# A change to a kernel

A Trainium2 kernel in Tile for eight cores. Each change is traced through the code before it is run; then its result is given, and at the end why.

## The inputs

From the reference program:

~~~python
kernel_name = 'mk_sandwich_d1_jaxref_r8_2fe901'
~~~

The reference program's inputs, by name, type and shape, before any split over the cores:

~~~text
L0_attn_x: bfloat16 [1, 2048, 128]
L0_attn_Wq: bfloat16 [128, 128]
L0_attn_Wk: bfloat16 [128, 128]
L0_attn_Wv: bfloat16 [128, 128]
L0_attn_gq: bfloat16 [8]
L0_attn_gk: bfloat16 [8]
L0_attn_Wo: bfloat16 [128, 128]
L0_attn_bo: bfloat16 [128]
L0_attn_ln_w: bfloat16 [128]
L0_attn_ln_b: bfloat16 [128]
L0_ffn_ln_gamma: bfloat16 [128]
L0_ffn_ln_beta: bfloat16 [128]
L0_ffn_router_w: bfloat16 [128, 8]
L0_ffn_gate_up_w: bfloat16 [8, 128, 1024]
L0_ffn_down_w: bfloat16 [8, 512, 128]
L0_ffn_shared_gate_up_w: bfloat16 [128, 256]
L0_ffn_shared_down_w: bfloat16 [128, 128]
~~~

## The kernel

This version passes the check below.

~~~python
import math
import numpy as np
import concourse.bass as bass
import concourse.tile as tile
from concourse import mybir
F32 = mybir.dt.float32
BF16 = mybir.dt.bfloat16
F16 = mybir.dt.float16
ACT = mybir.ActivationFunctionType
ALU = mybir.AluOpType
AX = mybir.AxisListType
NCORES = 8
D = 128
H = 16
HD = 8
TOK = 256
NT = TOK // 128
THRESH = 0.29514
SHARP = 15.0
EPS = 1e-5
E = 8
F = 512
FC = F // 128
SIG10 = 1.0 / (1.0 + math.exp(-10.0))
SIGM10 = 1.0 / (1.0 + math.exp(10.0))
ALL = [list(range(NCORES))]
GROUPS = [(0, 0), (0, 64), (1, 0), (1, 64)]
M = 64
HPM = 128 // M
def input_shard_spec():
    return {"L0_attn_x": (None, ("core_a", "core_b", "hbm"), None)}
def kernel(tc, ins, outs):
    nc = tc.nc
    out = outs[0]
    pid = nc.vector.partition_id()
    NG = len(GROUPS)
    eye = np.eye(128, dtype=np.float16)
    hm = np.zeros((128, H, 32), np.float16)
    for p in range(128):
        hm[p, p // HD, :] = 1.0
    rep = np.zeros((128, 128), np.float16)
    for p in range(128):
        rep[p % HD, p] = 1.0
    iot = np.tile(np.arange(E, dtype=np.float16), (128, 1))
    cen = (np.eye(128) - 1.0 / 128.0).astype(np.float16)
    eye_d = nc.inline_tensor(eye, name="eye_table")
    c16_d = nc.inline_tensor(np.concatenate([rep, hm.reshape(128, -1), iot, cen], axis=1), name="c16_table")
    pos = np.zeros((128, HPM), np.float32)
    for p in range(128):
        pos[p, (p // HD) % HPM] = 1.0
    c32 = np.concatenate([pos, np.full((128, 1), math.sqrt(EPS * D)), np.eye(128)[:, :2], np.ones((128, M))], axis=1).astype(np.float32)
    c32_d = nc.inline_tensor(c32, name="c32_table")
    with (
        tc.sbuf_pool(name="const", bufs=1) as cst,
        tc.sbuf_pool(name="work", bufs=2) as wk,
        tc.sbuf_pool(name="sig", bufs=7) as sgp,
        tc.psum_pool(name="ps_s", bufs=3) as ps_s,
        tc.psum_pool(name="ps_m", bufs=1) as ps_m,
        tc.sbuf_pool(name="gath", bufs=1) as gp,
        tc.manual_schedule(engines={mybir.EngineType.PE, mybir.EngineType.Activation, mybir.EngineType.DVE, mybir.EngineType.Pool}),
    ):
        x_sb = cst.tile([128, NT, D], BF16, name="x_sb")
        nc.sync.dma_start(out=x_sb[:], in_=ins["L0_attn_x"][0].rearrange("(n p) d -> p n d", p=128))
        ident = cst.tile([128, 128], F16, name="ident")
        nc.scalar.dma_start(out=ident[:], in_=eye_d[:])
        wall = cst.tile([128, 3, D], BF16, name="wall")
        nc.sync.dma_start(out=wall[:, 1, :], in_=ins["L0_attn_Wk"][:, :])
        nc.scalar.dma_start(out=wall[:, 0, :], in_=ins["L0_attn_Wq"][:, :])
        lnwb = cst.tile([128, 2], BF16, name="lnwb")
        nc.sync.dma_start(out=lnwb[:, 0:1], in_=ins["L0_attn_ln_w"][:].rearrange("(p o) -> p o", o=1))
        nc.sync.dma_start(out=lnwb[:, 1:2], in_=ins["L0_attn_ln_b"][:].rearrange("(p o) -> p o", o=1))
        consts = cst.tile([128, 256 + H * 32 + E], F16, name="consts")
        nc.sync.dma_start(out=consts[:], in_=c16_d[:])
        nc.sync.dma_start(out=wall[:, 2, :], in_=ins["L0_attn_Wv"][:, :])
        rep_t = consts[0:HD, 0:128]
        hmask = consts[:, 128 : 128 + H * 32].rearrange("p (h q) -> p h q", h=H)
        iota = consts[:, 128 + H * 32 : 128 + H * 32 + E]
        cen_t = consts[:, 128 + H * 32 + E :]
        g8 = cst.tile([HD, 2], BF16, name="g8")
        nc.gpsimd.dma_start(out=g8[:, 0:1], in_=ins["L0_attn_gq"][:].rearrange("(p o) -> p o", o=1))
        nc.gpsimd.dma_start(out=g8[:, 1:2], in_=ins["L0_attn_gk"][:].rearrange("(p o) -> p o", o=1))
        mhalf = cst.tile([128, 1], F32, name="mhalf")
        nc.gpsimd.memset(mhalf[:], -0.5)
        ones = cst.tile([128, 512], F16, name="ones")
        nc.vector.memset(ones[:], 1.0)
        mine = gp.tile([128, 2 * TOK], F16, name="mine")
        every = gp.tile([128, NCORES, 2 * TOK], F16, name="every")
        fin = gp.tile([128, NT, D], BF16, name="fin")
        evs = [gp.tile([M, NCORES, D], BF16, name=f"ev{g}") for g, (n, p0) in enumerate(GROUPS)]
        ccm = tc.collective(replica_groups=ALL, shared_outs=[every[:]] + [e[:] for e in evs], sems=1 + NG)
        cc = ccm.__enter__()
        warm = wk.tile([128, 1], F32, name="warm")
        nc.scalar.activation(out=warm[:], in_=ones[:, 0:1], func=ACT.Sqrt)
        idle_ps = ps_m.tile([128, 512], F32, name="idle_ps", tag="acc")
        def keep_warm(k, ps=None):
            for _ in range(k):
                nc.tensor.matmul(idle_ps[:] if ps is None else ps, lhsT=ones[:, 0:128], rhs=ones[:], start=True, stop=True, skip_group_check=True)
        keep_warm(7)
        st = wk.tile([128, NT, 6], F32, name="st")
        mv = cst.tile([128, NT, 2], F32, name="mv")
        xch = wk.tile([128, NT, D], F16, name="xch")
        for n in range(NT):
            nc.vector.bn_stats(out=st[:, n, :], in_=x_sb[:, n, :])
        for n in range(NT):
            nc.vector.bn_aggr(out=mv[:, n, :], in_=st[:, n, :])
        va = wk.tile([128, 2, NT], F32, name="va")
        nc.vector.tensor_scalar(out=va[:, 1, :], in0=mv[:, :, 1], scalar1=1.0 + EPS, scalar2=EPS * EPS, op0=ALU.mult, op1=ALU.add)
        nc.vector.tensor_scalar(out=va[:, 0, :], in0=mv[:, :, 1], scalar1=EPS, scalar2=None, op0=ALU.add)
        sd = wk.tile([128, 2, NT], F32, name="sd")
        nc.scalar.activation(out=sd[:], in_=va[:], func=ACT.Sqrt)
        rs = cst.tile([128, 2, NT], F32, name="rs")
        nc.vector.reciprocal(out=rs[:], in_=sd[:])
        for n in range(NT):
            nc.vector.tensor_scalar(out=xch[:, n, :], in0=x_sb[:, n, :], scalar1=mv[:, n, 0:1], scalar2=rs[:, 1, n : n + 1], op0=ALU.subtract, op1=ALU.mult)
        rv = wk.tile([128, NT], F32, name="rv")
        nc.vector.tensor_tensor(out=rv[:], in0=rs[:, 0, :], in1=sd[:, 1, :], op=ALU.mult)
        xT_ps = ps_s.tile([128, NT, 128], F16, name="xT_ps", tag="s")
        xT = wk.tile([128, NT, 128], F16, name="xT")
        xTs = wk.tile([128, NT, 128], F16, name="xTs")
        for n in range(NT):
            nc.tensor.transpose(xT_ps[:, n, :], xch[:, n, :], ident[:])
        keep_warm(1)
        for n in range(NT):
            nc.vector.tensor_scalar(out=xTs[:, n, :], in0=xT_ps[:, n, :], scalar1=lnwb[:, 0:1], scalar2=lnwb[:, 1:2], op0=ALU.mult, op1=ALU.add)
        nc.scalar.copy(out=xT[:], in_=xT_ps[:])
        qk_ps = ps_s.tile([128, NT, 512], F32, name="qk_ps", tag="s")
        for n in range(NT):
            nc.tensor.matmul(qk_ps[:, n, 0 : 2 * D], lhsT=xTs[:, n, :], rhs=wall[:, 0:2, :], start=True, stop=True)
        vg_ps = ps_s.tile([128, 2, 512], F32, name="vg_ps", tag="s")
        for n in range(NT):
            nc.tensor.matmul(vg_ps[:, 0, n * D : (n + 1) * D], lhsT=xT[:, n, :], rhs=wall[:, 2, :], start=True, stop=True)
        nc.tensor.matmul(vg_ps[:, 0, NT * D : NT * D + 2], lhsT=rep_t, rhs=g8[:], start=True, stop=True)
        gcol = cst.tile([128, 2], F32, name="gcol")
        keep_warm(4)
        qT = cst.tile([128, TOK], F16, name="qT")
        sq = wk.tile([128, NT, 2 * H, HD], F32, name="sq")
        ss = wk.tile([128, NT, 2 * H], F32, name="ss")
        nrm = wk.tile([128, NT, 2 * H], F32, name="nrm")
        rn = wk.tile([128, NT, 2 * H], F32, name="rn")
        qkh = wk.tile([128, NT, 2 * H, HD], F16, name="qkh")
        dummy = wk.tile([128, 1], F32, name="dummy")
        qmg = [cst.tile([128, H, M], F16, name=f"qm{g}") for g, (n, p0) in enumerate(GROUPS)]
        def make_qm(g, h0, h1):
            n, p0 = GROUPS[g]
            m = M
            a = m // 32
            nc.vector.tensor_tensor(
                out=qmg[g][:, h0:h1, :].rearrange("p h (a q) -> p h a q", q=32),
                in0=qT[:, n * 128 + p0 : n * 128 + p0 + m].rearrange("p (o a q) -> p o a q", o=1, q=32).to_broadcast([128, h1 - h0, a, 32]),
                in1=hmask[:, h0:h1, :].unsqueeze(2).to_broadcast([128, h1 - h0, a, 32]),
                op=ALU.mult,
            )
        v_sb = wk.tile([128, NT, D], F32, name="v_sb")
        bd = cst.tile([128, 2, H, HD], F16, name="bd")
        def l2_scale(n):
            nc.vector.scalar_tensor_tensor(
                out=qkh[:, n],
                in0=rn[:, n, :].unsqueeze(2).to_broadcast([128, 2 * H, HD]),
                scalar=1e12,
                in1=qk_ps[:, n, 0 : 2 * D].rearrange("p (h d) -> p h d", d=HD),
                op0=ALU.min,
                op1=ALU.mult,
            )
        def l2_transpose(n):
            qkT_ps = (ps_s if n else ps_m).tile([128, 2, 128], F16, name="qkT_ps", tag="s" if n else "m")
            for t in (0, 1):
                nc.tensor.transpose(qkT_ps[:, t, :], qkh[:, n, t * H : (t + 1) * H, :].rearrange("p h d -> p (h d)"), ident[:])
            return qkT_ps
        def l2_copy(n, qkT_ps):
            nc.vector.tensor_copy(out=qT[:, n * 128 : (n + 1) * 128], in_=qkT_ps[:, 0, :])
            nc.vector.tensor_copy(out=mine[:, n * 128 : (n + 1) * 128], in_=qkT_ps[:, 1, :])
        for n in range(NT):
            nc.scalar.activation(out=sq[:, n].rearrange("p a b -> p (a b)"), in_=qk_ps[:, n, 0 : 2 * D], func=ACT.Square)
            nc.vector.tensor_reduce(out=ss[:, n, :], in_=sq[:, n], axis=AX.X, op=ALU.add)
        nc.scalar.copy(out=gcol[:], in_=vg_ps[:, 0, NT * D : NT * D + 2])
        for n in range(NT):
            nc.scalar.activation(out=nrm[:, n, :], in_=ss[:, n, :], func=ACT.Sqrt)
        nc.scalar.activation(out=dummy[:], in_=nrm[:, NT - 1, 0:1], func=ACT.Sigmoid)
        for n in range(NT):
            nc.vector.reciprocal(out=rn[:, n, :], in_=nrm[:, n, :])
            l2_scale(n)
        t_ps = [l2_transpose(n) for n in range(NT)]
        keep_warm(2)
        l2_copy(0, t_ps[0])
        make_qm(0, 0, 8)
        make_qm(0, 8, 16)
        l2_copy(1, t_ps[1])
        make_qm(1, 0, 8)
        make_qm(1, 8, 16)
        for n in range(NT):
            nc.scalar.activation(out=v_sb[:, n, :], in_=vg_ps[:, 0, n * D : (n + 1) * D], func=ACT.Copy, scale=rv[:, n : n + 1])
        for t in (1, 0):
            nc.gpsimd.tensor_scalar(out=bd[:, t], in0=hmask[:, :, 0:HD], scalar1=gcol[:, t : t + 1], scalar2=None, op0=ALU.mult)
        flags = {"started": False}
        accs = {}
        kv = [mine] + [None] * (NCORES - 1)
        def unit_list(g, js):
            m = M
            kts = [(j, n) for j in js for n in range(NT)]
            cols = [(j, n, c) for j, n in kts for c in range(0, H * m, 512)]
            return [(g, cols[i : i + 2]) for i in range(0, len(cols), 2)]
        def emit_s(u):
            g, cols = u
            ps = ps_s.tile([128, 2, 512], F32, name="s_ps", tag="s")
            q = qmg[g][:].rearrange("p h q -> p (h q)")
            for k, (j, n, c) in enumerate(cols):
                nc.tensor.matmul(ps[:, k, :], lhsT=kv[j][:, n * 128 : (n + 1) * 128], rhs=q[:, c : c + 512], start=True, stop=True)
            return ps
        def emit_sig(ps):
            sg = sgp.tile([128, 2, 512], F16, name="sg")
            nc.scalar.activation(out=sg[:], in_=ps[:], func=ACT.Sigmoid, bias=-SHARP * THRESH, scale=SHARP)
            return sg
        def emit_av(u, sg):
            g, cols = u
            m = M
            w = HD * (128 // m)
            acc = accs["acc"]
            for k, (j, n, c) in enumerate(cols):
                for b in range(4):
                    i = c // 128 + b
                    nc.tensor.matmul(
                        acc[:, g, i * w : (i + 1) * w],
                        lhsT=sg[:, k, b * 128 : (b + 1) * 128],
                        rhs=kv[j][:, TOK + n * 128 + i * w : TOK + n * 128 + (i + 1) * w],
                        start=not flags["started"],
                        stop=True,
                        skip_group_check=True,
                    )
                    flags["started"] = True
        EARLY = 4
        sched = []
        for g in range(EARLY):
            sched += [(u, False) for u in unit_list(g, [0])]
        NEARLY = len(sched)
        for g in range(NG):
            us = unit_list(g, range(0 if g >= EARLY else 1, NCORES))
            sched += [(u, i == len(us) - 1) for i, u in enumerate(us)]
        pend = []
        def push_s(i):
            u, last = sched[i]
            pend.append((u, emit_sig(emit_s(u)), last))
        push_s(0)
        push_s(1)
        for n in range(NT):
            nc.tensor.matmul(vg_ps[:, 1, n * D : (n + 1) * D], lhsT=mine[:, n * 128 : (n + 1) * 128], rhs=bd[:, 1].rearrange("p h d -> p (h d)"), start=True, stop=True)
        nc.vector.tensor_tensor(out=mine[:, TOK:], in0=vg_ps[:, 1, 0 : NT * D], in1=v_sb[:].rearrange("p n d -> p (n d)"), op=ALU.mult)
        inc = cc.remote_dma_broadcast_einops(every[:], mine[:], remote_sem=cc.sems[0], repeat="R p f -> S p R f")
        cc.wait_inc(cc.sems[0], inc, acquire=[every[:]])
        accs["acc"] = ps_m.tile([128, NG, D], F32, name="acc", tag="acc")
        make_qm(2, 0, H)
        make_qm(3, 0, H)
        for i in range(2, NEARLY):
            push_s(i)
            if len(pend) > 3:
                pu, psg, pl = pend.pop(0)
                emit_av(pu, psg)
        last_copy = None
        for j in range(1, NCORES):
            t = cst.tile([128, 2 * TOK], F16, name=f"kv{j}")
            last_copy = nc.vector.tensor_copy(out=t[:], in_=every[:, bass.ds((pid + j) % NCORES, 1), :].rearrange("p o f -> p (o f)"))
            kv[j] = t
        def later(d):
            tc.add_manual_dep(d.ins, last_copy.ins.name, mybir.DependencyInfo(mybir.DependencyClass.Sync, mybir.DependencyReason.DATA), reason="after the gather")
        def load(shape, src, name, dt=BF16):
            t = cst.tile(shape, dt, name=name)
            later(nc.sync.dma_start(out=t[:], in_=src))
            return t
        wo = load([128, D], ins["L0_attn_Wo"][:, :], "wo")
        c32_t = load([128, HPM + 3 + M], c32_d[:], "c32", F32)
        bob = load([128, D], ins["L0_attn_bo"][:].partition_broadcast(128), "bob")
        gbb = cst.tile([128, 2], BF16, name="gbb")
        later(nc.sync.dma_start(out=gbb[:, 0:1], in_=ins["L0_ffn_ln_gamma"][:].rearrange("(p o) -> p o", o=1)))
        later(nc.sync.dma_start(out=gbb[:, 1:2], in_=ins["L0_ffn_ln_beta"][:].rearrange("(p o) -> p o", o=1)))
        rw = load([128, E], ins["L0_ffn_router_w"][:, :], "rw")
        sgu = load([128, 256], ins["L0_ffn_shared_gate_up_w"][:, :], "sgu")
        sdn = load([128, D], ins["L0_ffn_shared_down_w"][:, :], "sdn")
        guw = cst.tile([128, E, 2 * F], BF16, name="guw")
        dnw = cst.tile([128, E, FC, D], BF16, name="dnw")
        for e in range(E):
            later(nc.sync.dma_start(out=guw[:, e, :], in_=ins["L0_ffn_gate_up_w"][e]))
            later(nc.sync.dma_start(out=dnw[:, e, :, :], in_=ins["L0_ffn_down_w"][e].rearrange("(c p) d -> p c d", p=128)))
        gMg = []
        xc = cst.tile([128, NT, D], F32, name="xc")
        var1 = cst.tile([128, NT], F32, name="var1")
        boc = cst.tile([128, D + 1], F32, name="boc")
        woc = cst.tile([128, D], F16, name="woc")
        bo16 = cst.tile([2, D + 1], F16, name="bo16")
        acc = accs["acc"]
        todo = []
        TO = {
            ("PE", "DVE"): 0.2, ("PE", "ACT"): 0.2, ("ACT", "PE"): 0.18, ("ACT", "DVE"): 0.15, ("DVE", "PE"): 0.16, ("DVE", "ACT"): 0.14,
            ("DVE", "DVE"): 0.12, ("POOL", "DVE"): 0.08, ("ACT", "POOL"): 0.05, ("ACT", "ACT"): 0.05,
        }
        now = {"crit": False}
        class Tile:
            def __init__(self):
                self.readers = []
                self.t = None
        class Op:
            def __init__(self, eng, dur, prio, fn, deps=(), ring=None, bank=None, reads=(), acc=None, reserve=0, after=0.0, kind=None):
                self.eng, self.dur, self.prio, self.fn = eng, dur, prio, fn
                self.deps = list(deps)
                self.ring, self.bank, self.acc, self.reserve, self.after, self.kind = ring, bank, acc, reserve, after, kind
                self.start, self.end, self.crit = None, None, now["crit"]
                for t in reads:
                    t.readers.append(self)
                todo.append(self)
        class Done:
            def __init__(self, eng, end):
                self.eng, self.end, self.start = eng, end, end
        def T(*args, **kw):
            return wk.tile(*args, bufs=1, **kw)
        def f_xc():
            for n in range(NT):
                nc.vector.tensor_scalar(out=xc[:, n, :], in0=x_sb[:, n, :], scalar1=mv[:, n, 0:1], scalar2=None, op0=ALU.subtract)
            nc.vector.tensor_scalar(out=var1[:], in0=mv[:, :, 1], scalar1=1.0 + EPS, scalar2=1.0 + EPS + EPS * EPS, op0=ALU.mult, op1=ALU.add)
        def f_wo():
            wom = wk.tile([128, 2], F32, name="wom")
            nc.vector.tensor_reduce(out=wom[:, 0:1], in_=wo[:], axis=AX.X, op=ALU.add)
            nc.vector.tensor_reduce(out=wom[:, 1:2], in_=bob[:], axis=AX.X, op=ALU.add)
            nc.vector.tensor_scalar(out=wom[:], in0=wom[:], scalar1=1.0 / D, scalar2=None, op0=ALU.mult)
            nc.vector.tensor_scalar(out=woc[:], in0=wo[:], scalar1=wom[:, 0:1], scalar2=None, op0=ALU.subtract)
            nc.vector.tensor_scalar(out=boc[:, 0:D], in0=bob[:], scalar1=wom[:, 1:2], scalar2=None, op0=ALU.subtract)
            nc.vector.tensor_copy(out=boc[:, D:], in_=c32_t[:, HPM : HPM + 1])
        def f_bo():
            nc.vector.tensor_copy(out=bo16[:], in_=boc[0:2])
            bo32 = wk.tile([2, D + 1], F32, name="bo32")
            nc.vector.tensor_tensor(out=bo32[:], in0=boc[0:2], in1=bo16[:], op=ALU.subtract)
            nc.vector.tensor_scalar(out=bo32[:], in0=bo32[:], scalar1=c32_t[0:2, HPM + 2 : HPM + 3], scalar2=None, op0=ALU.mult)
            nc.vector.scalar_tensor_tensor(out=bo16[:], in0=bo16[:], scalar=c32_t[0:2, HPM + 1 : HPM + 2], in1=bo32[:], op0=ALU.mult, op1=ALU.add)
        o_xc = Op("DVE", 0.5, 5, f_xc)
        o_wo = Op("DVE", 1.3, 5, f_wo, after=4.5)
        o_bo = Op("DVE", 1.2, 5, f_bo, [o_wo])
        def gate_ops(g):
            n, p0 = GROUPS[g]
            b, v = Tile(), {}
            def mm():
                v["ps"] = ps_m.tile([128, M], F32, name="gt_ps", tag="m")
                nc.tensor.matmul(v["ps"][:], lhsT=bd[:, 0].rearrange("p h d -> p (h d)"), rhs=qT[:, n * 128 + p0 : n * 128 + p0 + M], start=True, stop=True)
            def mask():
                gM = cst.tile([128, HPM, M], F32, name=f"gM{g}")
                for hh in range(HPM):
                    nc.vector.tensor_scalar(out=gM[:, hh, :], in0=v["ps"][:], scalar1=c32_t[:, hh : hh + 1], scalar2=None, op0=ALU.mult)
                gMs[g] = gM
            gMs = gM_of
            o = Op("PE", 0.05, 4, mm, [o_bo], bank=b)
            return Op("DVE", 0.4, 5, mask, [o], reads=[b])
        gM_of = {}
        o_gM = [gate_ops(g) for g in range(NG)]
        o_s, o_sig, o_av, last_av = [], [], [], {}
        st = {}
        def unit_ops(i):
            u, last = sched[i]
            r = Tile()
            def fs():
                st["s", i] = emit_s(u)
            def fsig():
                st["g", i] = emit_sig(st.pop(("s", i)))
            o_s.append(Op("PE", 0.53, 1.5, fs, o_s[-1:], ring=r, kind="S"))
            deps = [o_s[-1]] + o_sig[-1:]
            if len(o_sig) + len(pend) >= 7:
                deps.append(o_av[len(o_sig) + len(pend) - 7])
            o_sig.append(Op("ACT", 0.904, 3, fsig, deps, reads=[r], kind="sig"))
            o_av.append(Op("PE", 0.2, 5, lambda: emit_av(u, st.pop(("g", i))), [o_sig[-1], o_av[-1]], acc="w", reserve=int(last), kind="av"))
            if last:
                last_av[u[0]] = o_av[-1]
        for k, (u, sg, last) in enumerate(pend):
            o_av.append(Op("PE", 0.2, 5, lambda u=u, sg=sg: emit_av(u, sg), [Done("ACT", 0.3 + 0.904 * k)] + o_av[-1:], acc="w", kind="av"))
        for i in range(NEARLY, len(sched)):
            unit_ops(i)
        be = 128 // M
        batches = [[E]] + [list(range(i, i + be)) for i in range(0, E, be)]
        NB = len(batches)
        ws = [len(es) * (FC if es[0] < E else 1) * M for es in batches]
        def rest(g):
            tail = now["crit"] = g == NG - 1
            n, p0 = GROUPS[g]
            m = M
            P = slice(p0, p0 + m)
            pc = -0.5 - 0.05 * g
            pm = 3.0 + 0.3 * g if g >= NG - 1 else 0.55
            v = {}
            def f_cg():
                v["cg"] = T([128, D], F16, name="cg", tag=f"cg{g}")
                nc.vector.tensor_copy(out=v["cg"][:], in_=acc[:, g, :])
                nc.vector.memset(acc[:, g, 0:m], 0.0)
            def f_cT():
                v["cT_ps"] = ps_m.tile([128, 128], F16, name="cT_ps", tag="m")
                nc.tensor.transpose(v["cT_ps"][:], v["cg"][:], ident[:])
            def f_gm():
                v["cT"] = T([128, HPM, m], F16, name="cT", tag=f"cT{g}")
                nc.vector.tensor_tensor(out=v["cT"][:], in0=v["cT_ps"][:].rearrange("p (a b) -> p a b", a=HPM), in1=gM_of[g][:], op=ALU.mult)
            def f_amm():
                v["s"] = T([128, 2], F32, name="s12", tag=f"s12{g}")
                v["junk"] = T([128, 2, D + 1], F32, name="junk", tag=f"junk{g}")
                a_ps = v["a"] = v["a_ps"] = ps_m.tile([128, D + 1], F32, name="a_ps", tag="m")
                if tail:
                    nc.tensor.matmul(a_ps[P, :], lhsT=ones[0:2, 0:m], rhs=bo16[:], start=True, stop=False)
                for hh in range(HPM):
                    nc.tensor.matmul(a_ps[P, 0:D], lhsT=v["cT"][:, hh, :], rhs=woc[:], start=hh == 0 and not tail, stop=hh == HPM - 1)
            def f_a():
                a = v["a"] = T([128, D + 1], F32, name="a", tag=f"a{g}")
                nc.gpsimd.memset(a[P, D:], math.sqrt(EPS * D))
                nc.vector.tensor_tensor(out=a[P, 0:D], in0=v["a_ps"][P, 0:D], in1=boc[P, 0:D], op=ALU.add)
            def f_s1():
                a, s = v["a"], v["s"]
                if tail:
                    nc.scalar.activation(out=v["junk"][P, 0], in_=a[P], func=ACT.Square, scale=1.0 / math.sqrt(D), accum_out=s[P, 0:1])
                else:
                    nc.vector.scalar_tensor_tensor(out=v["junk"][P, 0], in0=a[P], scalar=1.0 / D, in1=a[P], op0=ALU.mult, op1=ALU.mult, accum_out=s[P, 0:1])
            def f_s2():
                nc.vector.scalar_tensor_tensor(
                    out=v["junk"][P, 1, 0:D], in0=v["a"][P, 0:D], scalar=2.0 * (1.0 + EPS) / D, in1=xc[P, n, :], op0=ALU.mult, op1=ALU.mult, accum_out=v["s"][P, 1:2]
                )
            def f_r1():
                v["r1"] = T([128, 1], F32, name="r1", tag=f"r1{g}")
                nc.gpsimd.tensor_tensor(out=v["r1"][P], in0=v["s"][P, 0:1], in1=mhalf[P], op=ALU.pow)
            def f_v2():
                r1 = v["r1"]
                v2 = v["v2"] = T([128, 2], F32, name="v2", tag=f"v2{g}")
                nc.vector.scalar_tensor_tensor(out=v2[P, 0:1], in0=r1[P], scalar=-EPS * (1.0 + EPS), in1=v["s"][P, 1:2], op0=ALU.mult, op1=ALU.add)
                nc.vector.scalar_tensor_tensor(out=v2[P, 1:2], in0=v2[P, 0:1], scalar=r1[P], in1=var1[P, n : n + 1], op0=ALU.mult, op1=ALU.add)
            def f_r2():
                v["r2"] = T([128, 1], F32, name="r2", tag=f"r2{g}")
                nc.gpsimd.tensor_tensor(out=v["r2"][P], in0=v["v2"][P, 1:2], in1=mhalf[P], op=ALU.pow)
            def f_x1c():
                v["x1c"] = T([128, D], F32, name="x1c", tag=f"x1c{g}")
                nc.vector.scalar_tensor_tensor(out=v["x1c"][P], in0=v["a"][P, 0:D], scalar=v["r1"][P], in1=xc[P, n, :], op0=ALU.mult, op1=ALU.add)
            def f_xb():
                v["xb"] = T([128, D], F16, name="xb", tag=f"xb{g}")
                nc.vector.tensor_scalar(out=v["xb"][P], in0=v["x1c"][P], scalar1=v["r2"][P], scalar2=None, op0=ALU.mult)
            def f_bTmm():
                v["bT_ps"] = ps_m.tile([128, 128], F16, name="bT_ps", tag="m")
                nc.tensor.transpose(v["bT_ps"][:, :m], v["xb"][P], ident[P, p0 : p0 + m])
            def f_bT():
                v["bT"] = T([128, 128], F16, name="bT", tag=f"bT{g}")
                nc.vector.tensor_scalar(out=v["bT"][:, :m], in0=v["bT_ps"][:, :m], scalar1=gbb[:, 0:1], scalar2=gbb[:, 1:2], op0=ALU.mult, op1=ALU.add)
            def f_l():
                l_ps = ps_m.tile([128, 256], F32, name="l_ps", tag="m")
                v["l_ps"] = l_ps[:, 0:E]
                nc.tensor.matmul(v["l_ps"][P], lhsT=v["bT"][:, :m], rhs=rw[:], start=True, stop=True)
                gu = v["shared"] = l_ps[:, 128:256].rearrange("p (a q) -> p a q", a=2)
                gus[0] = (gu[:, 0, :], gu[:, 1, :])
                for i in range(2):
                    nc.tensor.matmul(gu[:, i, :], lhsT=sgu[:, i * 128 : (i + 1) * 128], rhs=v["bT"][:, :m], start=True, stop=True)
            def f_mx():
                v["mx"] = T([128, 8], F32, name="mx", tag=f"mx{g}")
                nc.vector.max(out=v["mx"][P], in_=v["l_ps"][P])
            def f_ix():
                ix = T([128, 8], mybir.dt.uint32, name="ix", tag=f"ix{g}")
                nc.vector.max_index(out=ix[P], in_max=v["mx"][P], in_values=v["l_ps"][P])
                e12 = v["e12"] = T([128, 3, E], F32, name="e12", tag=f"e12{g}")
                nc.vector.tensor_tensor(
                    out=e12[P, 0:2], in0=iota[P].unsqueeze(1).to_broadcast([m, 2, E]), in1=ix[P, 0:2].unsqueeze(2).to_broadcast([m, 2, E]), op=ALU.is_equal
                )
                nc.vector.tensor_tensor(out=e12[P, 2], in0=e12[P, 0], in1=e12[P, 1], op=ALU.subtract)
            def f_w2():
                mx = v["mx"]
                w2 = v["w2"] = T([128, 1], F32, name="w2", tag=f"w2{g}")
                nc.scalar.activation(out=w2[P], in_=mx[P, 1:2], func=ACT.Sigmoid, bias=mx[P, 0:1], scale=-1.0)
            def f_cm():
                v["comb"] = T([128, E], F16, name="comb", tag=f"comb{g}")
                e12 = v["e12"]
                nc.vector.scalar_tensor_tensor(out=v["comb"][P], in0=e12[P, 2], scalar=v["w2"][P], in1=e12[P, 1], op0=ALU.mult, op1=ALU.add)
            def f_cb():
                cb = v["cb"] = ps_m.tile([128, 512], F32, name="cb", tag="m")
                for e in range(E):
                    nc.tensor.matmul(
                        cb[:, e * m : (e + 1) * m], lhsT=v["comb"][P, e : e + 1].to_broadcast([m, 128]), rhs=ident[P, p0 : p0 + m], start=True, stop=True
                    )
            e0 = E // 2 if tail else 0
            def f_cbs():
                v["cbs"] = T([128, e0, m], F16, name="cbs")
                nc.scalar.copy(out=v["cbs"][:].rearrange("p e q -> p (e q)"), in_=v["cb"][:, : e0 * m])
            def f_combT():
                v["combT"] = T([128, E, m], F16, name="bTc", tag=f"bTc{g}")
                nc.vector.tensor_tensor(
                    out=v["combT"][:, e0:],
                    in0=v["cb"][:, e0 * m : E * m].rearrange("p (e q) -> p e q", q=m),
                    in1=v["bT"][:, :m].rearrange("p (o q) -> p o q", o=1).to_broadcast([128, E - e0, m]),
                    op=ALU.mult,
                )
            gus, gks, gcs, ps, sgs, hs = {}, {}, {}, {}, {}, {}
            bk = [Tile() for _ in range(6)]
            cg = Op("DVE", 0.28, 0, f_cg, [last_av[g]], acc="r", reserve=-1)
            cT = Op("PE", 0.07, 1, f_cT, [cg], bank=bk[0])
            gm = Op("DVE", 0.2, pc, f_gm, [cT, o_gM[g]], reads=[bk[0]])
            amm = Op("PE", 0.25 if tail else 0.13, 1, f_amm, [gm], bank=bk[1])
            a = amm if tail else Op("DVE", 0.2, pc, f_a, [amm], reads=[bk[1]])
            s1 = Op("ACT" if tail else "DVE", 0.25 if tail else 0.2, pc, f_s1, [a, amm], reads=[bk[1]] if tail else [])
            s2 = Op("DVE", 0.2, pc, f_s2, [a, amm] + ([s1] if tail else []), reads=[bk[1]] if tail else [])
            r1 = Op("POOL", 0.5, 0, f_r1, [s1])
            v2 = Op("DVE", 0.33, pc, f_v2, [r1, s2])
            x1c = Op("DVE", 0.27, pc + 0.05, f_x1c, [r1, v2], reads=[bk[1]] if tail else [])
            r2 = Op("POOL", 0.5, 0, f_r2, [v2])
            xb = Op("DVE", 0.2, pc, f_xb, [r2, x1c])
            bTm = Op("PE", 0.05, 1, f_bTmm, [xb], bank=bk[2])
            bT = Op("DVE", 0.22, pc, f_bT, [bTm], reads=[bk[2]])
            lm = Op("PE", 0.14, 1, f_l, [bT], bank=bk[3])
            mx = Op("DVE", 0.08, pc, f_mx, [lm], reads=[bk[3]])
            ix = Op("DVE", 0.45, pc, f_ix, [mx], reads=[bk[3]])
            w2 = Op("ACT", 0.19, 0, f_w2, [mx])
            cm = Op("DVE", 0.08, pc, f_cm, [ix, w2])
            cb = Op("PE", 0.27, 1, f_cb, [cm], bank=bk[4])
            combT = Op("DVE", 0.33 if tail else 0.6, pc, f_combT, [cb], reads=[bk[4]])
            if tail:
                cbs = Op("ACT", 0.27, 0, f_cbs, [cb], reads=[bk[4]])
            def gu_mm(k, half):
                for i, e in enumerate(batches[k]):
                    for f in range(FC):
                        o = (i * FC + f) * m
                        w0 = half * F + f * 128
                        rhs = v["combT"][:, e, :m] if half and e >= e0 else v["bT"][:, :m]
                        nc.tensor.matmul(gus[k][half][:, o : o + m], lhsT=guw[:, e, w0 : w0 + 128], rhs=rhs, start=True, stop=True)
            def gate_and_up(k):
                t = ps_s.tile([128, 2, 512], F32, name="gu_ps", tag="s")
                gus[k] = (t[:, 0, :], t[:, 1, :])
                gu_mm(k, 0)
                gu_mm(k, 1)
            def pair_mm(k, half):
                t = ps_s.tile([128, 2, 512], F32, name="gu_ps", tag="s")
                for i in range(2):
                    gus.setdefault(k + i, [None, None])[half] = t[:, i, :]
                    gu_mm(k + i, half)
            def shared_copy():
                gk = T([128, 2, m], F16, name="gsh", tag=f"gsh{g}")
                nc.scalar.copy(out=gk[:], in_=v["shared"])
                gks[0, 0], gks[0, 1] = gk[:, 0, :], gk[:, 1, :]
            def act_copy(k, half):
                gks[k, half] = T([128, ws[k]], BF16 if half else F16, name="gk", tag=f"gk{g}{k}{half}")
                nc.scalar.copy(out=gks[k, half][:, : ws[k]], in_=gus[k][half][:, : ws[k]])
            parts = [[k] for k in range(NB)] if tail else [list(range(0, 1 + NB // 2)), list(range(1 + NB // 2, NB))]
            part_of, off, wp = {}, {}, []
            for i, part in enumerate(parts):
                o = 0
                for k in part:
                    part_of[k], off[k] = i, o
                    o += ws[k]
                wp.append(o)
            def cut(ts, k):
                return ts[part_of[k]][:, off[k] : off[k] + ws[k]]
            def clip_part(k):
                i, w = part_of[k], ws[k]
                if i not in gcs:
                    gcs[i] = T([128, wp[i]], F16, name="gc", tag=f"gc{g}{i}")
                    ps[i] = T([128, wp[i]], BF16, name="p", tag=f"p{g}{i}")
                src = gks[k, 0][:, :w] if (k, 0) in gks else gus[k][0][:, :w]
                nc.vector.tensor_scalar(out=cut(gcs, k), in0=src, scalar1=-10.0, scalar2=10.0, op0=ALU.max, op1=ALU.min)
            def sigma(i):
                sgs[i] = T([128, wp[i]], F16, name="sgm", tag=f"sgm{g}{i}")
                nc.scalar.activation(out=sgs[i][:], in_=gcs[i][:], func=ACT.Sigmoid)
            def p_part(k):
                w = ws[k]
                nc.vector.tensor_tensor(out=cut(ps, k), in0=cut(gcs, k), in1=gks[k, 1][:, :w] if (k, 1) in gks else gus[k][1][:, :w], op=ALU.mult)
            def weigh(i):
                (k,) = parts[i]
                a = batches[k][0]
                sv = sgs[i][:].rearrange("p (e f q) -> p e f q", f=FC, q=m)
                nc.vector.tensor_tensor(out=sv, in0=sv, in1=v["cbs"][:, a : a + be].unsqueeze(2).to_broadcast([128, be, FC, m]), op=ALU.mult)
            def h_part(i):
                hs[i] = T([128, wp[i]], BF16, name="h", tag=f"h{g}{i}")
                nc.vector.tensor_tensor(out=hs[i][:], in0=ps[i][:], in1=sgs[i][:], op=ALU.mult)
            yT_ps = acc[:, g, 0:m]
            def y_mm(k):
                es = batches[k]
                nf = FC if es[0] < E else 1
                for i, e in enumerate(es):
                    for f in range(nf):
                        o = (i * nf + f) * m
                        nc.tensor.matmul(
                            yT_ps, lhsT=dnw[:, e, f, :] if e < E else sdn[:], rhs=cut(hs, k)[:, o : o + m], start=False, stop=True, skip_group_check=True
                        )
            ys, prev, gcd, pd = [], [], {}, {}
            gts, upd = {0: (lm, bk[3])}, {0: (lm, bk[3])}
            if tail:
                for k, half in ((1, 0), (1, 1), (3, 0), (3, 1)):
                    r = Tile()
                    late = half and batches[k][0] >= e0
                    prev = [Op("PE", 0.54, 2, lambda k=k, half=half: pair_mm(k, half), prev + [combT if late else bT], ring=r, kind="gu")]
                    (upd if half else gts).update({k: (prev[0], r), k + 1: (prev[0], r)})
            for k in range(NB):
                c0, c1 = (g, k, 0) in BY_ACT, (g, k, 1) in BY_ACT
                big = k > 0
                if big and not tail:
                    r = Tile()
                    prev = [Op("PE", 0.53, 1.4, lambda k=k: gate_and_up(k), [combT] + prev, ring=r, kind="gu")]
                    gts[k] = upd[k] = (prev[0], r)
                (src, r0), (up, r1) = gts[k], upd[k]
                if tail and not big:
                    c0 = c1 = True
                    up = src = Op("ACT", 0.17, 0.5, shared_copy, [src, ix], reads=[r0])
                else:
                    if c0:
                        src = Op("ACT", 0.48, 2, lambda k=k: act_copy(k, 0), [src], reads=[r0])
                    if c1:
                        up = Op("ACT", 0.48, 2, lambda k=k: act_copy(k, 1), [up], reads=[r1])
                gcd[k] = Op("DVE", (0.2 if c0 else 0.6) if big else 0.14, pm if big or tail else pc, lambda k=k: clip_part(k), [src] if big else [src, ix], reads=[] if c0 else [r0])
                pd[k] = Op("DVE", (0.34 if c1 else 0.6) if big else 0.14, pm + 0.1 if big or tail else pc, lambda k=k: p_part(k), [gcd[k], up], reads=[] if c1 else [r1])
                part = parts[part_of[k]]
                if all(kk in pd for kk in part):
                    i = part_of[k]
                    n1 = wp[i] / 512
                    sg = Op("ACT", 0.09 + 0.43 * n1, 1, lambda i=i: sigma(i), [gcd[kk] for kk in part])
                    if tail and big and batches[k][0] < e0:
                        sg = Op("DVE", 0.34, pm - 0.05, lambda i=i: weigh(i), [sg, cbs])
                    h = Op("DVE", 0.07 + 0.27 * n1, pm - 0.1, lambda i=i: h_part(i), [pd[kk] for kk in part] + [sg])
                    for kk in part:
                        ys.append(Op("PE", 0.27 if kk else 0.04, 4, lambda kk=kk: y_mm(kk), [h, cg] + ys[-1:], acc="w", reserve=int(len(ys) == NB - 1)))
            def f_yT():
                v["yT"] = T([128, 128], F16, name="yT", tag=f"yT{g}")
                nc.vector.tensor_copy(out=v["yT"][:, :m], in_=yT_ps)
            slot = g == NG - 2
            def f_fmm():
                if slot:
                    nc.vector.memset(acc[:, 0, :], 0.0)
                    v["f_ps"] = acc[:, 0, :]
                    return
                f_ps = v["f_ps"] = ps_m.tile([128, D + 1], F32, name="f_ps", tag="m")
                if tail:
                    nc.tensor.matmul(f_ps[P, D:], lhsT=c32_t[0:1, HPM + 3 :], rhs=c32_t[0:1, HPM : HPM + 1], start=True, stop=True, skip_group_check=True)
            def f_fmm2():
                nc.tensor.matmul(v["f_ps"][P, 0:D], lhsT=v["yT"][:, :m], rhs=cen_t, start=not slot, stop=True, skip_group_check=True)
            def f_f():
                f = v["f"] = T([128, D + 1], F32, name="f", tag=f"f{g}")
                nc.gpsimd.memset(f[P, D:], math.sqrt(EPS * D))
                nc.vector.tensor_copy(out=f[P, 0:D], in_=v["f_ps"][P, 0:D])
            def f_s3():
                s3 = v["s3"] = T([128, 1], F32, name="s3", tag=f"s3{g}")
                junk2 = T([128, D + 1], F32, name="junk2", tag=f"junk2{g}")
                if tail:
                    f = v["f"] = v["f_ps"]
                    nc.scalar.activation(out=junk2[P], in_=f[P], func=ACT.Square, scale=1.0 / math.sqrt(D), accum_out=s3[P])
                else:
                    f = v["f"]
                    nc.vector.scalar_tensor_tensor(out=junk2[P], in0=f[P], scalar=1.0 / D, in1=f[P], op0=ALU.mult, op1=ALU.mult, accum_out=s3[P])
            def f_r3():
                v["r3"] = T([128, 1], F32, name="r3", tag=f"r3{g}")
                nc.gpsimd.tensor_tensor(out=v["r3"][P], in0=v["s3"][P], in1=mhalf[P], op=ALU.pow)
            def f_xr():
                v["xr"] = T([128, D], F32, name="xr", tag=f"xr{g}")
                nc.gpsimd.tensor_scalar(out=v["xr"][P], in0=v["x1c"][P], scalar1=mv[P, n, 0:1], scalar2=None, op0=ALU.add)
            def f_fin():
                if not tail:
                    fr = T([128, D], F32, name="fr", tag="fr")
                    nc.gpsimd.tensor_scalar(out=fr[P], in0=v["f"][P, 0:D], scalar1=v["r3"][P], scalar2=None, op0=ALU.mult)
                    nc.gpsimd.tensor_tensor(out=fin[P, n, :], in0=fr[P], in1=v["xr"][P], op=ALU.add)
                    return
                nc.vector.scalar_tensor_tensor(out=fin[P, n, :], in0=v["f"][P, 0:D], scalar=v["r3"][P], in1=v["xr"][P], op0=ALU.mult, op1=ALU.add)
            def f_out():
                ev = evs[g]
                k = cc.remote_dma_broadcast_einops(ev[:], fin[P, n, :], remote_sem=cc.sems[1 + g], repeat="R p f -> S p R f")
                cc.wait_inc(cc.sems[1 + g], k, acquire=[ev[:]])
                nc.sync.dma_start(out=out[0].rearrange("(r t) d -> t r d", r=NCORES)[n * 128 + p0 : n * 128 + p0 + m], in_=ev[:])
            yT = Op("DVE", 0.13, 0.5, f_yT, [ys[-1]], acc="r", reserve=0 if slot else -1)
            if slot:
                fm = Op("DVE", 0.15, 4, f_fmm, [yT_of[0], cg], acc="r")
                fm2 = Op("PE", 0.12, 0, f_fmm2, [yT, fm], acc="w")
                f = Op("DVE", 0.2, 0.5, f_f, [fm2], acc="r", reserve=-1)
            else:
                fm = Op("PE", 0.05, 1, f_fmm, [ys[-1]], bank=bk[5])
                fm2 = Op("PE", 0.12, 1, f_fmm2, [yT, fm])
            yT_of[g] = yT
            if tail:
                s3 = Op("ACT", 0.25, 0, f_s3, [fm2], reads=[bk[5]])
            else:
                if not slot:
                    f = Op("DVE", 0.2, 3, f_f, [fm2], reads=[bk[5]])
                s3 = Op("DVE", 0.2, 3, f_s3, [f])
            r3 = Op("POOL", 0.5, 1, f_r3, [s3])
            xr = Op("POOL", 0.4, 4.5, f_xr, [x1c])
            o_fin = Op("DVE" if tail else "POOL", 0.27 if tail else 1.0, 3, f_fin, [r3, xr], reads=[bk[5]] if tail else [])
            Op("POOL", 1.0, 2, f_out, [o_fin])
        BY_ACT = {(2, 3, 0), (2, 4, 0), (3, 1, 0), (3, 2, 0), (3, 3, 0), (3, 4, 0), (3, 2, 1)}
        yT_of = {}
        for g in range(NG - 1):
            rest(g)
        warm_ps = []
        warm_on = Op("PE", 0.01, 2.5, lambda: warm_ps.append(ps_s.tile([128, 2, 512], F32, name="warm_ps", tag="s")), o_s[-1:], ring=Tile(), kind="warm")
        rest(NG - 1)
        free = {"PE": 0.0, "ACT": 2.1, "DVE": 0.2, "POOL": 0.0}
        rings = []
        for k in range(3):
            t = Tile()
            t.readers.append(Done("ACT", 0.3 + 0.904 * k))
            rings.append(t)
        banks = [Tile()]
        state = {"gu": Tile(), "pe": 0.0, "dve": 0.0, "res": 0, "since": 9, "nsig": len(o_sig)}
        def ready(o):
            t = o.after
            for d in o.deps:
                if d.end is None:
                    return None
                t = max(t, d.end + TO.get((d.eng, o.eng), 0.0))
            if state["nsig"] > 0 and o.kind not in ("S", "sig", "av"):
                t += {"ACT": 0.5, "PE": 0.25}.get(o.eng, 0.0)
            for tile, pool, back in ((o.ring, rings, 3), (o.bank, banks, 1)):
                if tile is not None:
                    for d in pool[-back].readers:
                        if d.end is None:
                            return None
                        t = max(t, d.end + 0.1)
            if o.acc == "w":
                if state["res"] and o.prio:
                    return None
                t = max(t, state["dve"] + 0.17)
            elif o.acc == "r":
                t = max(t, state["pe"] + 0.2)
            if o.kind == "gu" and state["nsig"] > 0:
                if state["since"] < 2:
                    return None
                for d in state["gu"].readers:
                    if d.end is None:
                        return None
                    t = max(t, d.end - 0.7)
            return t
        def rank(o):
            return o.prio + (0 if o.crit or state["nsig"] else 1)
        def wait(o, other):
            d = rank(o) - rank(other)
            return (0.6 if d > 0 and other.crit and not o.crit and not state["nsig"] else 0.4 if d > 0.9 else 0.1) * o.dur
        order = []
        while todo:
            best = {}
            for o in todo:
                t = ready(o)
                if t is None:
                    continue
                t = max(t, free[o.eng])
                best.setdefault(o.eng, []).append((t, o))
            pick = None
            for eng, c in best.items():
                t0, o0 = min(c, key=lambda x: (x[0], rank(x[1])))
                t1, o1 = min([x for x in c if x[0] <= t0 + wait(o0, x[1])], key=lambda x: (rank(x[1]), x[0]))
                if pick is None or t1 < pick[0]:
                    pick = (t1, o1)
            t, o = pick
            o.start, o.end = t, t + o.dur
            free[o.eng] = o.end
            todo.remove(o)
            order.append(o)
            if o.ring is not None:
                rings.append(o.ring)
                state["since"] = 0 if o.kind == "gu" else state["since"] + 1
                if o.kind == "gu":
                    state["gu"] = o.ring
            if o.bank is not None:
                banks.append(o.bank)
            if o.kind == "sig":
                state["nsig"] -= 1
            if o.acc == "w":
                state["pe"] = max(state["pe"], o.end)
            elif o.acc == "r":
                state["dve"] = max(state["dve"], o.end)
            state["res"] += o.reserve
        pe, ring_left = 0.0, 3
        for o in sorted(order, key=lambda o: o.start):
            if o.eng == "PE":
                if warm_ps and ring_left > 0 and o.ring is None:
                    for _ in range(int(0.5 * (o.start - pe) / 0.055)):
                        nc.tensor.matmul(warm_ps[0][:, 0, 0:128], lhsT=ones[:, 0:128], rhs=ones[:, 0:128], start=True, stop=True, skip_group_check=True)
                pe = o.end
            if warm_ps and o.ring is not None:
                ring_left -= 1
            o.fn()
        ccm.__exit__(None, None, None)
~~~

## The check

Each version is built for the chip and then run in the instruction-level simulator with its race detector on. The run must end, and the outputs must be finite and agree with the reference within bounds. A version can fail by a data race, a semaphore race, a deadlock, NaN or inf, wrong values, a read of memory that it has not written, or a refusal by the build. The simulator fills memory that was never written with NaN and refuses most reads of bytes that still belong to an earlier tile. Tile gives a tile its slot at its first write; tiles of one tag take their slots in the order in which the code first writes them, while other ready work may be reordered; a deadlock over slots is found when the kernel is built.

## Change 1, to the kernel above

~~~diff
--- before.py
+++ after.py
@@ -27,6 +27,22 @@
 GROUPS = [(0, 0), (0, 64), (1, 0), (1, 64)]
 M = 64
 HPM = 128 // M
+ORDER = [
+    14, 17, 15, 20, 11, 12, 23, 18, 1, 13, 21, 26, 24, 29, 16, 27, 19, 32, 22, 25, 30, 35, 33, 28, 2, 3, 31, 38, 36, 41, 34, 4, 44, 39, 42, 5, 37, 47,
+    40, 6, 45, 7, 48, 43, 50, 51, 8, 53, 46, 54, 56, 9, 49, 10, 57, 52, 59, 55, 62, 182, 60, 183, 65, 184, 58, 185, 68, 63, 61, 66, 71, 64, 69, 186,
+    188, 67, 74, 72, 77, 70, 73, 80, 75, 187, 189, 190, 191, 78, 192, 193, 81, 194, 83, 76, 84, 195, 79, 196, 86, 197, 89, 198, 199, 82, 203, 200, 87,
+    90, 204, 92, 201, 93, 95, 85, 88, 96, 202, 0, 205, 91, 98, 94, 99, 206, 101, 207, 102, 97, 104, 105, 235, 107, 236, 108, 208, 237, 238, 209, 110,
+    100, 111, 211, 216, 239, 103, 210, 113, 106, 114, 116, 109, 112, 240, 217, 241, 218, 242, 243, 244, 119, 219, 115, 245, 212, 117, 246, 122, 213,
+    220, 120, 222, 118, 247, 248, 121, 125, 123, 249, 221, 250, 252, 214, 128, 215, 251, 256, 131, 253, 257, 254, 126, 129, 134, 132, 223, 124, 255,
+    224, 258, 259, 135, 225, 260, 137, 138, 127, 130, 140, 143, 261, 227, 226, 133, 262, 141, 263, 146, 136, 228, 139, 144, 269, 147, 288, 229, 149,
+    289, 270, 290, 142, 271, 264, 150, 152, 291, 145, 155, 153, 292, 293, 294, 158, 295, 265, 156, 296, 272, 159, 148, 297, 266, 273, 298, 285, 299,
+    267, 161, 151, 274, 275, 154, 162, 300, 301, 268, 164, 302, 167, 230, 232, 157, 276, 303, 304, 165, 309, 310, 277, 278, 170, 305, 168, 279, 280,
+    281, 306, 335, 173, 171, 174, 282, 160, 307, 283, 231, 233, 308, 176, 179, 311, 163, 312, 177, 166, 180, 284, 169, 172, 313, 175, 178, 181, 344,
+    314, 286, 345, 322, 346, 315, 316, 347, 348, 350, 323, 349, 351, 326, 353, 327, 324, 317, 352, 328, 354, 329, 355, 330, 356, 365, 375, 357, 325,
+    318, 366, 331, 319, 358, 376, 382, 320, 321, 359, 367, 360, 234, 340, 377, 332, 361, 378, 343, 333, 369, 383, 287, -3, 362, 370, 396, 390, 384, 371,
+    334, 372, 385, 364, 386, 363, -3, 336, 337, 397, 373, 391, 379, 338, 393, 380, 368, 398, 339, 387, 392, 388, 394, 399, 374, 400, -10, 381, -17, 389,
+    395, 401, 341, 403, 407, 342, 402, -4, 404, 405, 406, 408, 409,
+]
 def input_shard_spec():
     return {"L0_attn_x": (None, ("core_a", "core_b", "hbm"), None)}
 def kernel(tc, ins, outs):
@@ -677,89 +693,11 @@
         warm_ps = []
         warm_on = Op("PE", 0.01, 2.5, lambda: warm_ps.append(ps_s.tile([128, 2, 512], F32, name="warm_ps", tag="s")), o_s[-1:], ring=Tile(), kind="warm")
         rest(NG - 1)
-        free = {"PE": 0.0, "ACT": 2.1, "DVE": 0.2, "POOL": 0.0}
-        rings = []
-        for k in range(3):
-            t = Tile()
-            t.readers.append(Done("ACT", 0.3 + 0.904 * k))
-            rings.append(t)
-        banks = [Tile()]
-        state = {"gu": Tile(), "pe": 0.0, "dve": 0.0, "res": 0, "since": 9, "nsig": len(o_sig)}
-        def ready(o):
-            t = o.after
-            for d in o.deps:
-                if d.end is None:
-                    return None
-                t = max(t, d.end + TO.get((d.eng, o.eng), 0.0))
-            if state["nsig"] > 0 and o.kind not in ("S", "sig", "av"):
-                t += {"ACT": 0.5, "PE": 0.25}.get(o.eng, 0.0)
-            for tile, pool, back in ((o.ring, rings, 3), (o.bank, banks, 1)):
-                if tile is not None:
-                    for d in pool[-back].readers:
-                        if d.end is None:
-                            return None
-                        t = max(t, d.end + 0.1)
-            if o.acc == "w":
-                if state["res"] and o.prio:
-                    return None
-                t = max(t, state["dve"] + 0.17)
-            elif o.acc == "r":
-                t = max(t, state["pe"] + 0.2)
-            if o.kind == "gu" and state["nsig"] > 0:
-                if state["since"] < 2:
-                    return None
-                for d in state["gu"].readers:
-                    if d.end is None:
-                        return None
-                    t = max(t, d.end - 0.7)
-            return t
-        def rank(o):
-            return o.prio + (0 if o.crit or state["nsig"] else 1)
-        def wait(o, other):
-            d = rank(o) - rank(other)
-            return (0.6 if d > 0 and other.crit and not o.crit and not state["nsig"] else 0.4 if d > 0.9 else 0.1) * o.dur
-        order = []
-        while todo:
-            best = {}
-            for o in todo:
-                t = ready(o)
-                if t is None:
-                    continue
-                t = max(t, free[o.eng])
-                best.setdefault(o.eng, []).append((t, o))
-            pick = None
-            for eng, c in best.items():
-                t0, o0 = min(c, key=lambda x: (x[0], rank(x[1])))
-                t1, o1 = min([x for x in c if x[0] <= t0 + wait(o0, x[1])], key=lambda x: (rank(x[1]), x[0]))
-                if pick is None or t1 < pick[0]:
-                    pick = (t1, o1)
-            t, o = pick
-            o.start, o.end = t, t + o.dur
-            free[o.eng] = o.end
-            todo.remove(o)
-            order.append(o)
-            if o.ring is not None:
-                rings.append(o.ring)
-                state["since"] = 0 if o.kind == "gu" else state["since"] + 1
-                if o.kind == "gu":
-                    state["gu"] = o.ring
-            if o.bank is not None:
-                banks.append(o.bank)
-            if o.kind == "sig":
-                state["nsig"] -= 1
-            if o.acc == "w":
-                state["pe"] = max(state["pe"], o.end)
-            elif o.acc == "r":
-                state["dve"] = max(state["dve"], o.end)
-            state["res"] += o.reserve
-        pe, ring_left = 0.0, 3
-        for o in sorted(order, key=lambda o: o.start):
-            if o.eng == "PE":
-                if warm_ps and ring_left > 0 and o.ring is None:
-                    for _ in range(int(0.5 * (o.start - pe) / 0.055)):
-                        nc.tensor.matmul(warm_ps[0][:, 0, 0:128], lhsT=ones[:, 0:128], rhs=ones[:, 0:128], start=True, stop=True, skip_group_check=True)
-                pe = o.end
-            if warm_ps and o.ring is not None:
-                ring_left -= 1
-            o.fn()
+        assert sorted(k for k in ORDER if k >= 0) == list(range(len(todo)))
+        for k in ORDER:
+            if k >= 0:
+                todo[k].fn()
+            else:
+                for _ in range(-k):
+                    nc.tensor.matmul(warm_ps[0][:, 0, 0:128], lhsT=ones[:, 0:128], rhs=ones[:, 0:128], start=True, stop=True, skip_group_check=True)
         ccm.__exit__(None, None, None)
~~~

### Trace

1. Hunks in order.
   - Hunk 1 adds a constant `ORDER`: indices into `todo`, plus negative entries.
   - Hunk 2 removes the host-side list scheduler (`ready`, `rank`, `wait`, the `order` loop and the sorted emission). In its place stand an assertion that the non-negative entries are a permutation of `range(len(todo))` and a loop that calls `todo[k].fn()`, or issues `-k` small matmuls into `warm_ps[0][:, 0, 0:128]`.
   - No tile, tag, shape or semaphore is altered. What moves is the order in which the instructions are traced.

2. What the removed block carried. `deps`, `ring`, `bank`, `acc` and `reserve` were only read by `ready`, and nothing reads them now. The order written down is the only thing that places a producer before its consumer. Tile orders accesses that it has seen; it cannot turn a later write into the producer of an earlier read.

3. Numbering of `todo`.
   - 0 is `o_xc`, 1 `o_wo`, 2 `o_bo`; 3 to 10 are four pairs of gate matmul and mask.
   - `NEARLY` is 4 groups × 2 units = 8. `push_s` leaves three entries in `pend`, so 11 to 13 are their `av` operations.
   - The rest of `sched` is 4 × 14 = 56 units of three operations each. Unit i takes 14+3i (S), 15+3i (sig) and 16+3i (av), ending at 181.
   - `rest(0)` starts at 182: cg 182, cT 183, gm 184, amm 185, a 186, s1 187, s2 188, r1 189, v2 190, x1c 191, r2 192, and so on to `f_out` at 234.
   - `rest(1)` is 235 to 287. `rest(2)` is 288 to 342, with two `act_copy` operations and one slot path. `warm_on` is 343. `rest(3)` is 344 to 409.
   - The total is 410, and the last entry of `ORDER` is 409, so the numbering agrees.

4. First entries: `14, 17, 15, 20, 11, 12, 23, 18, 1, 13, 21`. S0, S1, sig0 and S2 come before the pending `av` 11 and 12. The sigmoid of unit 0 (15) follows its S (14), and 16 follows 15. Unit 1 runs 17, 18, 19 in that order. `st.pop` therefore finds its keys on these trips.

5. Middle trip on tag `m`, which has one slot: 3 then 4, 5 then 6, 7 then 8, 9 then 10. Each mask reads its `gt_ps` before the next gate matmul allocates. Then come 182, 60, 183, 65, 184, 58, 185: the `cT_ps` read (184) precedes the `a_ps` allocation (185). 186 reads `a_ps` before 194 allocates `bT_ps`. This part is in order.

6. Tag `s`, three slots, at the end: 314, 322, 326, 365, 366, 367, 343, 368.
   - 365 comes three after 314, whose readers 315 and 316 are earlier. 366 takes over from 326, whose readers 327 and 329 are earlier. 367 takes over from 322, whose readers 323 and 325 are earlier.
   - `warm_ps` (343) takes over from 365, whose readers 375 and 382 are earlier. 368 takes over from 366, whose readers 377 and 383 are earlier.
   - Only one later tile of tag `s` follows the warm tile, and the runs `-3`, `-3`, `-10`, `-17` and `-4` write a live slot. 343 stands before the first negative entry, so `warm_ps[0]` exists.

7. Is `combT` ready for 368, which uses it for experts 4 to 7? 363 stands before 368. `cbs` (364) stands before `weigh` 379 and 387. 336, the second matmul of group 2, follows 334 and 335. These hold.

8. Operation 0. It is absent from the opening entries, and 1 appears ninth. The only 0 stands in `85, 88, 96, 202, 0, 205`, after `combT` of group 0 (202). The assertion is met, since it tests membership and not position. Which operations read what `f_xc` writes? `f_xc` is the sole writer of `xc` and `var1`:
   `nc.vector.tensor_scalar(out=xc[:, n, :], ...)` and `nc.vector.tensor_scalar(out=var1[:], ...)`.
   The readers are `f_s2` (`in1=xc[P, n, :]`), `f_v2` (`in1=var1[P, n : n + 1]`) and `f_x1c` (`in1=xc[P, n, :]`).

9. Group 0 has those readers at 188, 190 and 191. `ORDER` gives `69, 186, 188, 67, ...` and `187, 189, 190, 191, 78, 192`, all well before `202, 0`. `f_s2` thus reads `xc[0:64, 0, :]` when no earlier instruction has written any byte of `xc`. `xc` and `var1` are separate tiles of the `const` pool under names of their own, with no earlier initialisation.

10. Could the reader wait for the later write? Both are VectorE instructions, and DVE is in the `manual_schedule` set, so 188 is ahead of 0 in the stream. By program order the pair is a write after a read, so no wait makes 188 follow 0. The Trainium skill page on VectorE speaks of that queue as strict FIFO, which also leaves 188 first. The old scheduler never met this: `o_xc` had no deps and was ready at time 0 with DVE free at 0.2, so it was picked before any `f_s2`, although no `deps` entry named it.

11. The other groups: 241, 243 and 244 of group 1, 294, 296 and 297 of group 2, and 349, 351 and 352 of group 3 all follow 0. Only group 0 is hit. 1 precedes 2, and 2 precedes every gate mask, so `woc`, `boc` and `bo16` are written before use.

12. Weighing. One fault is certain on every schedule: operation 188 reads `xc` before `f_xc` has written it, followed by `var1` in 190. Its form is a read of never-written memory. Were that read let through, NaN in `s12`, `v2` and the outputs of group 0 would follow from it, so NaN ranks second. The slot and ring order elsewhere shows no earlier fault. The forecast is failure by an unwritten read.

Verdict before the run: it reads memory that it has not written, or goes out of bounds (chance of passing: 3 in 100).

### Result

The version read memory that it had not written, or went out of bounds.

~~~text
concourse.bass_interp.WorkerFailure: Worker process crashed during simulation: 1 (exit code 1), 2 (exit code 1), 3 (exit code 1), 4 (exit code 1), 5 (exit code 1), 6 (exit code 1), 7 (exit code 1), 8 (exit code 1)
Worker 1 raised RuntimeError: Attempt to read data for sbuf tensor xc_375 (id: 69) accessed memory that's uninitialized
(The other workers' errors are in this exception's `raised`, and on stderr.)
~~~

## Trying a fix

Steps 8 to 10 of the trace found this fault. The message's `xc_375` is the tile `xc`; its sole writer is operation 0, `f_xc`, which `ORDER` places after 202, while group 0 reads `xc` at 188 and 191 and `var1` at 190. Operation 0 has to precede 188.

~~~diff
--- before.py
+++ after.py
@@ -29,8 +29,8 @@
 HPM = 128 // M
 ORDER = [
-    14, 17, 15, 20, 11, 12, 23, 18, 1, 13, 21, 26, 24, 29, 16, 27, 19, 32, 22, 25, 30, 35, 33, 28, 2, 3, 31, 38, 36, 41, 34, 4, 44, 39, 42, 5, 37, 47,
+    0, 14, 17, 15, 20, 11, 12, 23, 18, 1, 13, 21, 26, 24, 29, 16, 27, 19, 32, 22, 25, 30, 35, 33, 28, 2, 3, 31, 38, 36, 41, 34, 4, 44, 39, 42, 5, 37, 47,
     40, 6, 45, 7, 48, 43, 50, 51, 8, 53, 46, 54, 56, 9, 49, 10, 57, 52, 59, 55, 62, 182, 60, 183, 65, 184, 58, 185, 68, 63, 61, 66, 71, 64, 69, 186,
     188, 67, 74, 72, 77, 70, 73, 80, 75, 187, 189, 190, 191, 78, 192, 193, 81, 194, 83, 76, 84, 195, 79, 196, 86, 197, 89, 198, 199, 82, 203, 200, 87,
-    90, 204, 92, 201, 93, 95, 85, 88, 96, 202, 0, 205, 91, 98, 94, 99, 206, 101, 207, 102, 97, 104, 105, 235, 107, 236, 108, 208, 237, 238, 209, 110,
+    90, 204, 92, 201, 93, 95, 85, 88, 96, 202, 205, 91, 98, 94, 99, 206, 101, 207, 102, 97, 104, 105, 235, 107, 236, 108, 208, 237, 238, 209, 110,
     100, 111, 211, 216, 239, 103, 210, 113, 106, 114, 116, 109, 112, 240, 217, 241, 218, 242, 243, 244, 119, 219, 115, 245, 212, 117, 246, 122, 213,
     220, 120, 222, 118, 247, 248, 121, 125, 123, 249, 221, 250, 252, 214, 128, 215, 251, 256, 131, 253, 257, 254, 126, 129, 134, 132, 223, 124, 255,
~~~

Operation 0 now comes first. Its inputs `x_sb` and `mv` are written before the list, and both `xc` and `var1` are filled before 188, 190 and 191. The list stays a permutation of 410 indices, and no slot or space total changes. A recount of tags `s` and `m`, the seven `sg` slots and the producers of each group shows no second fault. The remaining risk is a misplacement that this recount missed. Chance of passing: 94 in 100.

The patched version passed the check.

The run confirms that moving one entry closes the fault and that the rest of `ORDER` builds and runs; the patched version was not run on a chip. It cures the fault. The frozen order and the removal of the scheduler stay. Only the choice of a later DVE position is given up: any place in `ORDER` before 188 would have served. The run does not show that the front is the best one.

## Why change 1 failed

The rule comes from the code and the message: only the printed order can put `f_xc` ahead of its readers, change 1 put it behind those of group 0, and a VectorE read of unwritten SBUF bytes is refused. The assertion tests only that the entries form a permutation.

In the original kernel the same lines were safe because `o_xc` had no deps, and the list scheduler placed it at the start of the DVE work.

A chip would be harmed too (not run): the DVE queue is strict FIFO by the Trainium skill, page "PSUM — Partial Sum Buffer", so the second column of `s12`, `v2` and `x1c` of group 0 would use leftover SBUF bytes.

The trace in hindsight. Steps 8 and 9 decided it: the sole writer was found and its index located behind its first readers.

Step 2 is false where it says the fields "were only read by `ready`". The `order` loop also read `o.ring`, `o.bank`, `o.acc` and `o.reserve`, and the emission loop read `o.ring`. `ready` did not read `reserve` itself, only `state["res"]`. Its conclusion, that nothing reads them now, holds.

Step 10 attributes strict FIFO to the page on VectorE; the wording is that of the Trainium skill's pages on PSUM and TensorE, so the step's conclusion stands. Step 7 misnames 336: it is `f_fmm2`, and 335 before it is a memset in the slot path, so 336 is not a second matmul. The order that the step states for it holds.

The recount of operations agrees: 182, 235, 288, 343 and 344 as starts, 410 in all. The failing version had passed the build, where a deadlock over slots is found, but its simulation stopped at `xc`, so it did not test the rest of the slot and order findings of steps 5 to 7. The patched version keeps those entries in the same order and passed, which agrees with them.

To carry over. When a computed schedule is frozen into a printed order, find for each read of a tile the index of the operation that writes those bytes and check that it precedes the reader, above all for a producer that no `deps` entry ever named; a permutation assertion does not test this.
